# A change to a kernel

A Trainium2 kernel in Tile for eight cores. Each change is traced through the code before it is run; then its result is given, and at the end why.

## The inputs

From the reference program:

~~~python
kernel_name = 'mk_seq_postln_d1_jaxref_r8_4fed11'
~~~

The reference program's inputs, by name, type and shape, before any split over the cores:

~~~text
L0_attn_x: bfloat16 [4, 512, 256]
L0_attn_W_in: bfloat16 [256, 512]
L0_attn_conv_w: bfloat16 [256, 256, 4]
L0_attn_conv_b: bfloat16 [256]
L0_attn_W_x: bfloat16 [256, 160]
L0_attn_W_dt: bfloat16 [128, 256]
L0_attn_b_dt: bfloat16 [256]
L0_attn_A_log: bfloat16 [256, 16]
L0_attn_D: bfloat16 [256]
L0_attn_W_out: bfloat16 [256, 256]
L0_ffn_w_router: bfloat16 [256]
L0_ffn_wq: bfloat16 [256, 2048]
L0_ffn_bq: bfloat16 [2048]
L0_ffn_wk: bfloat16 [256, 1024]
L0_ffn_bk: bfloat16 [1024]
L0_ffn_wv: bfloat16 [256, 1024]
L0_ffn_bv: bfloat16 [1024]
L0_ffn_wo: bfloat16 [2048, 256]
L0_ffn_w_gate: bfloat16 [256, 1024]
L0_ffn_w_up: bfloat16 [256, 1024]
L0_ffn_w_down: bfloat16 [1024, 256]
L0_ffn_ln1_w: bfloat16 [256]
L0_ffn_ln2_w: bfloat16 [256]
~~~

## The kernel

This version passes the check below.

~~~python
import math
import numpy as np
import concourse.bass as bass
from concourse import mybir
from concourse.libnrt import PhysicalAddress, get_dma_mask_from_physical, logical_to_physical_core_id
F32, F16, BF, U32 = mybir.dt.float32, mybir.dt.float16, mybir.dt.bfloat16, mybir.dt.uint32
A = mybir.AluOpType
AF = mybir.ActivationFunctionType
X = mybir.AxisListType.X
EIGHT = ("core_a", "core_b", "hbm")
def input_shard_spec():
    return {
        "L0_attn_x": (("core_a", "core_b"), None, None),
        "L0_attn_W_dt": (None, "hbm"),
        "L0_attn_b_dt": ("hbm",),
        "L0_attn_A_log": ("hbm", None),
        "L0_attn_D": ("hbm",),
        "L0_ffn_wq": (None, EIGHT),
        "L0_ffn_bq": (EIGHT,),
        "L0_ffn_wk": (None, EIGHT),
        "L0_ffn_bk": (EIGHT,),
        "L0_ffn_wv": (None, EIGHT),
        "L0_ffn_bv": (EIGHT,),
    }
C_I, C_Z, C_IOTA, C_IOTB, C_TCOL, C_BAT = 0, 128, 376, 440, 504, 508
C_END = 516
CH = [(0, 128), (128, 256), (384, 128)]
def _const16():
    p = np.arange(128)
    c = np.zeros((128, C_END), np.float32)
    c[:, C_I:C_I + 128] = np.eye(128)
    c[p, C_Z + 120 + p // 16] = 1.0
    c[:, C_IOTA:C_IOTA + 64] = np.arange(64)[None, :]
    c[:, C_IOTB:C_IOTB + 64] = 511 - 2 * np.arange(64)[None, :]
    c[:, C_TCOL:C_TCOL + 4] = p[:, None] + 128 * np.arange(4)[None, :]
    c[:, C_BAT:C_BAT + 8] = 512 * (np.arange(8) // 2)[None, :]
    return c.astype(np.float16)
def _trig():
    inv = 1.0 / 10000.0 ** (np.arange(0, 128, 2, dtype=np.float32) / np.float32(128))
    ang = np.arange(512, dtype=np.float32)[:, None] * inv.astype(np.float32)
    return np.concatenate([np.cos(ang), np.cos(ang), np.sin(ang), np.sin(ang)], -1).astype(np.float16)
def kernel(tc, ins, outs):
    nc = tc.nc
    ve, sc, pe, gp, sp = nc.vector, nc.scalar, nc.tensor, nc.gpsimd, nc.sync
    out = outs[0][:, :, :].flatten_outer_dims()
    W = {k: ins[k][tuple(slice(None) for _ in ins[k].shape)] for k in ins}
    cst_d = nc.inline_tensor(_const16(), name="cst16")
    eye_d = nc.inline_tensor(np.eye(128, dtype=np.float32), name="eye32")
    trig_d = nc.inline_tensor(_trig(), name="trig16")
    ENG = mybir.EngineType
    with (
        tc.sbuf_pool(name="w", bufs=1) as wp,
        tc.sbuf_pool(name="t", bufs=2) as tp,
        tc.psum_pool(name="ps", bufs=1) as pp,
    ):
        def psum(tag, bufs):
            return pp.tile([128, 512], F32, tag=tag, bufs=bufs, name=f"ps_{tag}")
        def psA():
            return psum("A", 2)
        def psB():
            return psum("B", 4)
        def psO():
            return psum("O", 1)
        def T(shape, dt, name):
            return wp.tile(list(shape), dt, name=name)
        yall = [T([128, 8, n_], F16, f"yall{c}") for c, (_, n_) in enumerate(CH[:2])]
        yp = T([128, 128], F16, "yp")
        ball = [T([128, 8, 128 if n_ == 128 else 256], BF, f"ball{c}") for c, (_, n_) in enumerate(CH)]
        xg = T([128, 8, 130], F16, "xg")
        aall = T([128, 8, 64], BF, "aall")
        fall = T([128, 2, 256], BF, "fall")
        xn = T([128, 4, 256], BF, "xn")
        cw = T([128, 2, 1024], BF, "cw")
        cst = T([128, C_END], F16, "cst")
        win = T([128, 2, 512], BF, "win")
        wx = T([128, 2, 160], BF, "wx")
        wdt = T([128, 128], BF, "wdt")
        wout = T([128, 2, 256], BF, "wout")
        rowsL = T([32, 128], BF, "rowsL")
        alog = T([128, 16], BF, "alog")
        cbr = T([1, 256], BF, "cbr")
        bdr = T([1, 128], BF, "bdr")
        bvr = T([1, 128], BF, "bvr")
        dbc = T([128, 128], BF, "dbc")
        I32 = T([128, 128], F32, "I32")
        wrb = T([128, 256], BF, "wrb")
        zz = T([128, 256], F16, "zz")
        ve.memset(zz[:], 0.0)
        onesr = T([1, 256], F16, "onesr")
        ve.memset(onesr[:], 1.0)
        ve.memset(rowsL[:], 0.0)
        cwv = W["L0_attn_conv_w"].rearrange("(h o) i k -> h o (i k)", h=2)
        xv = W["L0_attn_x"][0].rearrange("(i p) c -> p i c", p=128)
        winv = W["L0_attn_W_in"].rearrange("(h p) c -> p h c", p=128)
        sp.dma_start(out=cst[:, 0:C_I + 128], in_=cst_d[:, 0:C_I + 128])
        sc.dma_start(out=cw[:, 0, :], in_=cwv[0])
        sp.dma_start(out=xn[:, 0, :], in_=xv[:, 0, :])
        sp.dma_start(out=win[:, :, 0:256], in_=winv[:, :, 0:256])
        sc.dma_start(out=cw[:, 1, :], in_=cwv[1])
        sc.preload_act_table_set("natural_log_exp_and_others")
        gp.dma_start(out=alog[:], in_=W["L0_attn_A_log"][:, :])
        gp.dma_start(out=cbr[:], in_=W["L0_attn_conv_b"][None, :])
        gp.dma_start(out=bdr[:], in_=W["L0_attn_b_dt"][None, :])
        sp.dma_start(out=wx[:], in_=W["L0_attn_W_x"].rearrange("(h p) c -> p h c", p=128))
        sp.dma_start(out=xn[:, 1:3, :], in_=xv[:, 1:3, :])
        sp.dma_start(out=wdt[:], in_=W["L0_attn_W_dt"][:, :])
        sp.dma_start(out=cst[:, C_I + 128:], in_=cst_d[:, C_I + 128:])
        sp.dma_start(out=dbc[:], in_=W["L0_attn_D"][None, :].to_broadcast([128, 128]))
        sp.dma_start(out=xn[:, 3, :], in_=xv[:, 3, :])
        sp.dma_start(out=win[:, :, 256:512], in_=winv[:, :, 256:512])
        sp.dma_start(out=wout[:], in_=W["L0_attn_W_out"].rearrange("(h p) c -> p h c", p=128))
        sp.dma_start(out=I32[:], in_=eye_d[:])
        sp.dma_start(out=wrb[:], in_=W["L0_ffn_w_router"][None, :].to_broadcast([128, 256]))
        row_src = [("L0_ffn_bq", 2), ("L0_ffn_bk", 1), ("L0_ffn_ln1_w", 2), ("L0_ffn_ln2_w", 2), ("L0_ffn_w_router", 2)]
        r0 = {}
        n = 0
        for name, k in row_src:
            r0[name] = n
            sp.dma_start(out=rowsL[n:n + k, :], in_=W[name].rearrange("(k c) -> k c", c=128))
            n += k
        sp.dma_start(out=bvr[:], in_=W["L0_ffn_bv"][None, :])
        G = T([128, 4, 512], F16, "G")
        sp.dma_start(out=G[:, :, 256:512], in_=trig_d.rearrange("(i p) c -> p i c", p=128))
        wqk = T([128, 2, 3, 128], BF, "wqk")
        wv_ = T([128, 2, 128], BF, "wv_")
        wo = T([128, 16, 256], BF, "wo")
        wg = T([128, 2, 1024], BF, "wg")
        wu = T([128, 2, 1024], BF, "wu")
        wd = T([128, 8, 256], BF, "wd")
        sp.dma_start(out=wqk[:, :, 0:2, :], in_=W["L0_ffn_wq"].rearrange("(h p) (a c) -> p h a c", p=128, a=2))
        sp.dma_start(out=wqk[:, :, 2, :], in_=W["L0_ffn_wk"].rearrange("(h p) c -> p h c", p=128))
        sp.dma_start(out=wv_[:], in_=W["L0_ffn_wv"].rearrange("(h p) c -> p h c", p=128))
        sp.dma_start(out=wo[:], in_=W["L0_ffn_wo"].rearrange("(j p) c -> p j c", p=128))
        sp.dma_start(out=wg[:], in_=W["L0_ffn_w_gate"].rearrange("(h p) c -> p h c", p=128))
        sp.dma_start(out=wu[:], in_=W["L0_ffn_w_up"].rearrange("(h p) c -> p h c", p=128))
        sp.dma_start(out=wd[:], in_=W["L0_ffn_w_down"].rearrange("(j p) c -> p j c", p=128))
        I16 = cst[:, C_I:C_I + 128]
        pid_v = ve.partition_id()
        half_v = ve.snap(pid_v % 2)
        pid_p = pe.partition_id()
        half_p = pe.snap(pid_p % 2)
        oth_p = pe.snap(1 - pid_p % 2)
        bat_p = pe.snap((pid_p // 2) * 2)
        half_g = gp.snap(gp.partition_id() % 2)
        def const(v, name):
            t = T([128, 1], F32, name)
            gp.memset(t[:], v)
            return t
        eps5 = const(1e-5, "eps5")
        eps6 = const(1e-6, "eps6")
        epsr = const(1e-11, "epsr")
        epsb = const(2.5e-11, "epsb")
        ones16 = T([128, 128], F16, "ones16")
        gp.memset(ones16[:], 1.0)
        gp.memset(yp[:], 0.0)
        gp.memset(fall[:], 0.0)
        cT = T([128, 2, 4, 256], F16, "cT")
        cwr = cw[:].rearrange("p h (i k) -> p h i k", k=4)
        E16 = T([128, 2048], F16, "E16")
        EA = T([128, 2, 2048], BF, "EA")
        a32 = T([128, 16], F32, "a32")
        ah = T([128, 2, 16], BF, "ah")
        wxB = T([128, 2, 2, 128], F16, "wxB")
        diagD = T([128, 128], F16, "diagD")
        xT = T([128, 2, 512], BF, "xT")
        xcp = T([128, 2, 516], F16, "xcp")
        gp.memset(xcp[:, :, 0:3], 0.0)
        u = T([128, 2, 512], F16, "u")
        BC = T([128, 2, 512], F16, "BC")
        delta = T([128, 512], F16, "delta")
        du = T([128, 512], F16, "du")
        sr = T([128, 512], F16, "sr")
        dAr = {k: [T([128, k, 512 // k + 2], F32, f"dA{k}_{j}") for j in range(3)] for k in (2, 4)}
        bur = {k: [T([128, k, 512 // k + 2], F16, f"bu{k}_{j}") for j in range(3)] for k in (2, 4)}
        HH = [T([128, 16, n_ + 2], F16, f"HH{c}") for c, (_, n_) in enumerate(CH)]
        st = T([128, 4, 6], F32, "st")
        mv = T([128, 4, 2], F32, "mv")
        ow = T([128, 4], F32, "ow")
        lv = T([128, 3, 4], F32, "lv")
        dl = T([128, 2, 4], F32, "dl")
        rstd = T([128, 4], F32, "rstd")
        rc = T([128, 2, 4], F32, "rc")
        nb = T([128, 4], F32, "nb")
        score = T([128, 4], F32, "score")
        wrf = T([128, 256], F32, "wrf")
        sw = T([128, 1], F32, "sw")
        X1 = T([128, 4, 256], F16, "X1")
        vecs = T([128, 32], F32, "vecs")
        vrot = T([128, 32], F32, "vrot")
        wrot = T([128, 2, 3, 128], BF, "wrot")
        rrot = T([32, 128], BF, "rrot")
        wrc = T([128, 2], F16, "wrc")
        iot = T([128, 2, 32], F16, "iot")
        iot4 = T([128, 4, 32], F16, "iot4")
        cnt = T([128, 4, 2], F32, "cnt")
        scale = 1.0 / math.sqrt(128.0)
        scr = T([128, 4], F16, "scr")
        def vec(name, k=0):
            j = r0[name] + k
            return vecs[:, j:j + 1]
        def v2(ap, n):
            return ap[:, 0:2 * n].rearrange("p (h t) -> p h t", h=2)
        def evict(eng, dst, src):
            if eng is sc:
                sc.activation(dst, src, AF.Copy)
            else:
                ve.tensor_copy(dst, src)
        def warm(k, n):
            ps = psB()
            for _ in range(k):
                pe.matmul(ps[:, 0:n], zz[:, 0:128], zz[:, 0:n], start=True, stop=True)
        def conv_weights(oh):
            for ih in range(2):
                ps = psB()
                for k in range(4):
                    pe.matmul(ps[:, k * 128:(k + 1) * 128], cwr[:, oh, ih * 128:(ih + 1) * 128, k], I16, start=True, stop=True)
                evict(sc if ih == 0 else ve, cT[:, ih, :, oh * 128:(oh + 1) * 128], ps[:].rearrange("p (k o) -> p k o", k=4))
        def f1(c, eng):
            t0, n = CH[c]
            ps = psA()
            for h in range(2):
                for i in range(n // 128):
                    pe.matmul(ps[:, h * n + i * 128:h * n + (i + 1) * 128], xn[:, t0 // 128 + i, h * 128:(h + 1) * 128], I16, start=True, stop=True)
            evict(eng, xT[:, :, t0:t0 + n], v2(ps, n))
        def f2(c):
            t0, n = CH[c]
            ps = psA()
            for o in range(2):
                for h in range(2):
                    pe.matmul(ps[:, o * n:(o + 1) * n], win[:, h, o * 128:(o + 1) * 128], xT[:, h, t0:t0 + n], start=(h == 0), stop=(h == 1))
            return lambda eng: evict(eng, xcp[:, :, 3 + t0:3 + t0 + n], v2(ps, n))
        def conv_mms(c, ps):
            t0, n = CH[c]
            for o in range(2):
                first = True
                for h in range(2):
                    for k in range(4):
                        pe.matmul(ps[:, o * n:(o + 1) * n], cT[:, h, k, o * 128:(o + 1) * 128], xcp[:, h, t0 + k:t0 + k + n], start=first, stop=False)
                        first = False
                        yield
                pe.matmul(ps[:, o * n:(o + 1) * n], cbr[:, o * 128:(o + 1) * 128], onesr[:, 0:n], start=False, stop=True)
                yield
        def run(gen, k=99):
            for _ in range(k):
                if next(gen, 1):
                    return
        def silu_a(ps, w, tag):
            e = tp.tile([128, w], F32, tag=tag, name=tag)
            sc.activation(e[:], ps[:, 0:w], AF.Exp, scale=-1.0)
            sc.activation(e[:], e[:], AF.Ln, bias=1.0)
            sc.activation(e[:], e[:], AF.Exp, scale=-1.0)
            return e
        def f3u(c, ps, e):
            t0, n = CH[c]
            ve.tensor_tensor(u[:, :, t0:t0 + n], v2(ps, n), v2(e, n), A.mult)
        def f4(c, eng):
            t0, n = CH[c]
            sl = slice(t0, t0 + n)
            ps, pb = psA(), psA()
            for h in range(2):
                pe.matmul(ps[:, 0:n], wx[:, h, 0:128], u[:, h, sl], start=(h == 0), stop=(h == 1))
            dt = tp.tile([128, 256], F16, tag="dt", name="dt")
            evict(eng, dt[:, 0:n], ps[:, 0:n])
            for z in range(2):
                for h in range(2):
                    pe.matmul(pb[:, z * n:(z + 1) * n], wxB[:, h, z, :], u[:, h, sl], start=(h == 0), stop=(h == 1))
            def wdt_mm():
                pe.matmul(ps[:, 256:256 + n], wdt[:], dt[:, 0:n], start=True, stop=False)
                pe.matmul(ps[:, 256:256 + n], bdr[:], onesr[:, 0:n], start=False, stop=True)
            p = tp.tile([128, 256], F32, tag="p", name="p")
            def softplus():
                sc.activation(p[:, 0:n], ps[:, 256:256 + n], AF.Exp)
                sc.activation(p[:, 0:n], p[:, 0:n], AF.Ln, bias=1.0)
            def bc():
                sc.activation(BC[:, :, sl], v2(pb, n), AF.Copy)
            def fin():
                ve.scalar_tensor_tensor(delta[:, sl], p[:, 0:n], 20.0, ps[:, 256:256 + n], A.min, A.max)
                ve.tensor_tensor(du[:, sl], delta[:, sl], u[:, bass.ds(half_v, 1), sl].rearrange("p a t -> p (a t)"), A.mult)
            return wdt_mm, softplus, bc, fin
        def gate(t0, n):
            sl = slice(t0, t0 + n)
            ps = psA()
            for h in range(2):
                pe.matmul(ps[:, 0:n], win[:, h, bass.ds(half_p * 128 + 256, 128)], xT[:, h, sl], start=(h == 0), stop=(h == 1))
            e = silu_a(ps, n, f"eg{n}")
            return lambda: ve.tensor_tensor(sr[:, sl], ps[:, 0:n], e[:], A.mult)
        ybank = psum("Y", 1)
        units = []
        for c, (_, n_) in enumerate(CH):
            units += [(c, g, 512 // n_) for g in range(0, 16, 512 // n_)]
        first = {c: min(i for i, w in enumerate(units) if w[0] == c) for c in range(3)}
        pdu = {}
        dub_ = {}
        hcs = {}
        def ring(i):
            c, g0, k = units[i]
            return dAr[k][i % 3], bur[k][i % 3]
        def bcast(i):
            c, g0, k = units[i]
            t0, n = CH[c]
            sl = slice(t0, t0 + n)
            pd, pu = psB(), psB()
            pdu[i] = (pd, pu)
            for j in range(k):
                g = g0 + j
                pe.matmul(pu[:, j * n:(j + 1) * n], E16[:, g * 128:(g + 1) * 128], du[:, sl], start=True, stop=True)
            for j in range(k):
                g = g0 + j
                for z in range(2):
                    pe.matmul(pd[:, j * n:(j + 1) * n], EA[:, z, g * 128:(g + 1) * 128], delta[:, sl], start=(z == 0), stop=(z == 1))
        def act(i):
            c, g0, k = units[i]
            pd, pu = pdu[i]
            dA, bu_ = ring(i)
            dub = tp.tile([128, 512], F16, tag="dub", bufs=3, name="dub")
            dub_[i] = dub
            sc.activation(dub[:], pu[:], AF.Copy)
            sc.activation(dA[:, :, 2:], pd[:].rearrange("p (j t) -> p j t", j=k), AF.Exp)
        def bu(i, eng=None):
            c, g0, k = units[i]
            t0, n = CH[c]
            (eng or ve).tensor_tensor(ring(i)[1][:, :, 2:], dub_[i][:].rearrange("p (j t) -> p j t", j=k),
                                      BC[:, 0:1, t0:t0 + n].to_broadcast([128, k, n]), A.mult)
        def carry(i):
            c, g0, k = units[i]
            if c:
                gp.tensor_copy(ring(i)[1][:, :, 1], HH[c - 1][:, g0:g0 + k, CH[c - 1][1] + 1])
        def scan(i):
            c, g0, k = units[i]
            f = lambda ap: ap.rearrange("p j t -> p (j t)")
            dA, bu_ = ring(i)
            ve.tensor_tensor_scan(f(HH[c][:, g0:g0 + k, :]), f(dA[:]), f(bu_[:]), 0.0, A.mult, A.add)
        def hc(i, eng=None):
            c, g0, k = units[i]
            t0, n = CH[c]
            h = tp.tile([128, 512], F16, tag="hc", bufs=5, name="hc")
            hcs[i] = h
            (eng or gp).tensor_tensor(h[:].rearrange("p (j t) -> p j t", j=k), HH[c][:, g0:g0 + k, 2:],
                                      BC[:, 1:2, t0:t0 + n].to_broadcast([128, k, n]), A.mult)
        def nsum(i):
            c, g0, k = units[i]
            t0, n = CH[c]
            y = ybank[:, t0:t0 + n]
            if g0 == 0:
                pe.matmul(y, diagD[:], u[:, bass.ds(half_p, 1), t0:t0 + n].rearrange("p a t -> p (a t)"), start=True, stop=False)
            for j in range(k):
                g = g0 + j
                pe.matmul(y, cst[:, C_Z + 120 - 8 * g:C_Z + 248 - 8 * g], hcs[i][:, j * n:(j + 1) * n], start=False, stop=(g == 15))
        def step(i, hc_eng=None, lag=3):
            if i + 1 < len(units) and units[i + 1][0] == units[i][0]:
                bcast(i + 1)
                act(i + 1)
                bu(i + 1)
                carry(i + 1)
            if i - lag >= 0:
                nsum(i - lag)
            scan(i)
            hc(i, hc_eng)
        def begin(c):
            i = first[c]
            bcast(i)
            act(i)
            bu(i)
            carry(i)
        def late_prep():
            gp.tensor_scalar(wrf[:], wrb[:], 1.0, 0.0, A.mult, A.add)
            ve.reduce_sum(sw[:], wrb[:], axis=X)
            gp.tensor_scalar(sw[:], sw[:], 1.0 / 256, None, A.mult)
            gp.tensor_scalar(wrf[:], wrf[:], sw[:], 1.0, A.subtract, A.mult)
            gp.tensor_scalar(rrot[:, 0:64], rowsL[:, 64:128], -1.0, 1.0, A.mult, A.mult)
            gp.tensor_copy(rrot[:, 64:128], rowsL[:, 0:64])
            ps = psA()
            pe.matmul(ps[:, 0:32], rowsL[:], I16[0:32, 0:32], start=True, stop=True)
            pe.matmul(ps[:, 32:64], rrot[:], I16[0:32, 0:32], start=True, stop=True)
            sc.activation(vecs[:], ps[:, 0:32], AF.Copy)
            sc.activation(vrot[:], ps[:, 32:64], AF.Copy)
            j = r0["L0_ffn_bq"]
            gp.tensor_scalar(vecs[:, j:j + 2], vecs[:, j:j + 2], scale, None, A.mult)
            gp.tensor_scalar(vrot[:, j:j + 2], vrot[:, j:j + 2], scale, None, A.mult)
            gp.tensor_copy(wrc[:], vecs[:, r0["L0_ffn_w_router"]:r0["L0_ffn_w_router"] + 2])
            for z in range(2):
                gp.tensor_copy(iot[:, z, :], cst[:, bass.ds(half_g * 32 + (C_IOTB if z else C_IOTA), 32)])
            for t in range(4):
                gp.tensor_copy(iot4[:, t, :], iot[:, 0 if t in (0, 3) else 1, :])
        def late_prep2():
            gp.tensor_scalar(wrot[:, :, :, 0:64], wqk[:, :, :, 64:128], -1.0, 1.0, A.mult, A.mult)
            gp.tensor_copy(wrot[:, :, :, 64:128], wqk[:, :, :, 0:64])
        shared = [yall[0][:], yall[1][:], yp[:], ball[0][:], ball[1][:], ball[2][:], xg[:], aall[:], fall[:]]
        with tc.collective(replica_groups=[list(range(8))], sems=9, shared_outs=shared) as cc, \
                tc.manual_schedule(engines={ENG.PE, ENG.DVE, ENG.Activation, ENG.Pool}):
            S = cc.sems
            def p2p(body):
                for arm in tc.SwitchCoreId([ENG.Pool], n=256):
                    r = arm.logical % 8
                    par = arm.node_id_4 & 1
                    def send(dst, src, to, sem):
                        pd = logical_to_physical_core_id(arm.logical - r + to, par, trn_type="TRN2")
                        pa = PhysicalAddress.from_phys(pd)
                        cc.remote_dma(dst, src, remote_sem=sem, pid=pa.pnc, routing_id=pa.rid,
                                      dma_engine_mask=get_dma_mask_from_physical(arm.pa.phys, pd))
                    def inc(frm):
                        ps_ = logical_to_physical_core_id(arm.logical - r + frm, par, trn_type="TRN2")
                        return bin(get_dma_mask_from_physical(ps_, arm.pa.phys)).count("1")
                    body(r, send, inc)
            def make_yg(c):
                t0, n = CH[c]
                yg = T([128, n], F16, f"yg{c}")
                ve.tensor_tensor(yg[:], ybank[:, t0:t0 + n], sr[:, t0:t0 + n], A.mult)
                return yg
            def send_y(c):
                yg = make_yg(c)
                i = cc.remote_dma_broadcast_einops(yall[c][:], yg[:], remote_sem=S[c], repeat="R p f -> S p R f")
                cc.wait_inc(S[c], i, acquire=[yall[c][:]])
            pso = {}
            def post_pre(c):
                t0, n = CH[c]
                nt = n // 128
                tt = t0 // 128
                ps = psO() if c < 2 else psA()
                pso[c] = ps
                pe.matmul(ps[:, 0:nt * 256], I16, xn[:, tt:tt + nt, :].rearrange("p i f -> p (i f)"), start=True, stop=False)
                for i in range(nt):
                    o = ps[:, i * 256:(i + 1) * 256]
                    pe.matmul(o, onesr[:, 0:128], cbr[:], start=False, stop=False)
                    for h in range(2):
                        for k in range(4):
                            b = t0 + i * 128 + k
                            pe.matmul(o, xcp[:, h, b:b + 128], cT[:, h, k, :], start=False, stop=False)
            def post_y(c):
                t0, n = CH[c]
                nt = n // 128
                for i in range(nt):
                    o = pso[c][:, i * 256:(i + 1) * 256]
                    for h in range(2):
                        pe.matmul(o, yall[c][:, bass.ds(bat_p + h, 1), i * 128:(i + 1) * 128].rearrange("p a t -> p (a t)"),
                                  wout[:, h, :], start=False, stop=(h == 1 and i == nt - 1))
            def tiles(c):
                t0, n = CH[c]
                return [(t0 // 128 + i, pso[c][:, i * 256:(i + 1) * 256]) for i in range(n // 128)]
            def cols(c):
                t0, n = CH[c]
                return slice(t0 // 128, (t0 + n) // 128)
            def post_stats(c):
                cs = cols(c)
                junk = tp.tile([128, 256], F32, tag="junk", name="junk")
                for t, o in tiles(c):
                    ve.bn_stats(st[:, t, :], o)
                for t, o in tiles(c):
                    ve.bn_aggr(mv[:, t, :], st[:, t, :])
                sc.activation(lv[:, 0, cs], mv[:, cs, 1], AF.Ln, bias=eps5[:])
                sc.activation(rstd[:, cs], lv[:, 0, cs], AF.Exp, scale=-0.5)
                for t, o in tiles(c):
                    ve.tensor_tensor_reduce(out=junk[:], in0=o, in1=wrf[:], op0=A.mult, op1=A.add,
                                            accum_out=ow[:, t:t + 1], scale=1.0, scalar=0.0)
                ve.tensor_tensor(score[:, cs], ow[:, cs], rstd[:, cs], A.mult)
                ve.scalar_tensor_tensor(nb[:, cs], mv[:, cs, 0], -1.0, rstd[:, cs], A.mult, A.mult)
            def post_rows(c):
                cs = cols(c)
                sc.activation(lv[:, 1, cs], mv[:, cs, 1], AF.Ln, scale=1.0 + 1e-6, bias=epsr[:])
                sc.activation(lv[:, 2, cs], mv[:, cs, 1], AF.Ln, scale=1.0 + 2.5e-6, bias=epsb[:])
                for t, o in tiles(c):
                    sc.activation(X1[:, t, :], o, AF.Identity, scale=rstd[:, t:t + 1], bias=nb[:, t:t + 1])
                gp.tensor_tensor(dl[:, :, cs], lv[:, 1:3, cs], lv[:, 0:1, cs].to_broadcast([128, 2, cs.stop - cs.start]), A.subtract)
                sc.activation(rc[:, :, cs], dl[:, :, cs], AF.Exp, scale=-0.5)
                for t, o in tiles(c):
                    gp.tensor_scalar(G[:, t, 0:256], X1[:, t, :], rc[:, 0, t:t + 1], 1.0, A.mult, A.mult)
            def post_base(c):
                base = tp.tile([128, 2, 256], BF, tag="base", name="base")
                for i, (t, o) in enumerate(tiles(c)):
                    gp.tensor_scalar(base[:, i, :], X1[:, t, :], rc[:, 1, t:t + 1], 1.0, A.mult, A.mult)
                if CH[c][1] == 128:
                    mineb = tp.tile([128, 128], BF, tag="minebh", name="minebh")
                    gp.tensor_copy(mineb[:], base[:, 0, bass.ds(half_g * 128, 128)])
                else:
                    mineb = tp.tile([128, 256], BF, tag="mineb", name="mineb")
                    gp.tensor_copy(mineb[:], base[:, bass.ds(half_g, 1), :].rearrange("p a f -> p (a f)"))
                t0, n = CH[c]
                i = cc.remote_dma_broadcast_einops(ball[c][:], mineb[:], remote_sem=S[2 + c], repeat="R p f -> S p R f")
                cc.wait_inc(S[2 + c], i, acquire=[ball[c][:]])
                ov = out.rearrange("(b t) f -> t b f", b=4)
                if n == 128:
                    sp.dma_start(out=ov[t0:t0 + 128], in_=ball[c][:].rearrange("p (b h) f -> p b (h f)", b=4))
                else:
                    for h in range(2):
                        sp.dma_start(out=ov[t0 + h * 128:t0 + (h + 1) * 128], in_=ball[c][:].rearrange("p (b h) f -> p h b f", b=4)[:, h])
            warm(13, 256)
            psw = psB()
            pe.matmul(psw[:, 0:1], zz[:, 0:128], zz[:, bass.ds(half_p, 1)], start=True, stop=True)
            ve.tensor_copy(scr[:, 0:1], zz[:, bass.ds(half_v, 1)])
            gp.tensor_copy(scr[:, 1:2], zz[:, bass.ds(half_g, 1)])
            for k in (2, 4):
                for j in range(3):
                    gp.memset(dAr[k][j][:, :, 0:2], 0.0)
                    gp.memset(bur[k][j][:, :, 0:2], 0.0)
            sc.activation(a32[:], alog[:], AF.Exp)
            f1(0, ve)
            ve.tensor_scalar(a32[:], a32[:], 1e30, -1.0, A.min, A.mult)
            ve.tensor_copy(ah[:, 0, :], a32[:])
            ve.tensor_tensor(ah[:, 1, :], a32[:], ah[:, 0, :], A.subtract)
            def selectors(eng, k, what):
                i3 = I16[:, k * 32:(k + 1) * 32, None].to_broadcast([128, 32, 16])
                for w in what:
                    if w == 2:
                        eng.tensor_copy(E16[:, k * 512:(k + 1) * 512].rearrange("p (a b) -> p a b", b=16), i3)
                    else:
                        eng.tensor_tensor(EA[:, w, k * 512:(k + 1) * 512].rearrange("p (a b) -> p a b", b=16), i3,
                                          ah[:, w:w + 1, :].to_broadcast([128, 32, 16]), A.mult)
            warm(4, 128)
            f2(0)(ve)
            selectors(gp, 0, (2,))
            selectors(gp, 1, (2, 0))
            conv_weights(0)
            conv_weights(1)
            selectors(ve, 0, (0, 1))
            for h in range(2):
                gp.tensor_copy(wxB[:, h].rearrange("p z (a b) -> p z a b", b=16),
                               wx[:, h, 128:160].rearrange("p (z b) -> p z b", z=2)[:, :, None, :].to_broadcast([128, 2, 8, 16]))
            selectors(gp, 1, (1,))
            gp.tensor_tensor(diagD[:], I16, dbc[:], A.mult)
            selectors(gp, 2, (2, 0, 1))
            f1(1, ve)
            ps0 = psA()
            run(conv_mms(0, ps0))
            e0 = silu_a(ps0, 256, "e256")
            x1c = f2(1)
            f3u(0, ps0, e0)
            x1c(ve)
            wdt0, sp0, bc0, fin0 = f4(0, ve)
            ps1 = psO()
            cv1 = conv_mms(1, ps1)
            run(cv1, 3)
            wdt0()
            run(cv1, 8)
            sp0()
            bc0()
            fin0()
            begin(0)
            run(cv1)
            selectors(gp, 3, (2, 0, 1))
            step(0)
            e1 = silu_a(ps1, 512, "e512")
            step(1)
            f3u(1, ps1, e1)
            wdt1, sp1, bc1, fin1 = f4(1, sc)
            wdt1()
            step(2)
            sp1()
            bc1()
            fin1()
            begin(1)
            step(3)
            f1(2, sc)
            step(4)
            f2(2)(sc)
            g0 = gate(0, 384)
            step(5)
            g0()
            late_prep()
            ps2 = psA()
            run(conv_mms(2, ps2))
            step(6)
            send_y(0)
            e2 = silu_a(ps2, 256, "e256")
            post_pre(0)
            step(7)
            f3u(2, ps2, e2)
            wdt2, sp2, bc2, fin2 = f4(2, sc)
            wdt2()
            step(8)
            sp2()
            bc2()
            fin2()
            post_y(0)
            post_stats(0)
            late_prep2()
            step(9)
            g1 = gate(384, 128)
            post_rows(0)
            step(10)
            g1()
            post_base(0)
            post_pre(1)
            begin(2)
            step(11, ve)
            bcast(13)
            act(13)
            bu(13)
            carry(13)
            nsum(9)
            nsum(10)
            nsum(11)
            scan(12)
            hc(12)
            send_y(1)
            bcast(14)
            act(14)
            bu(14)
            carry(14)
            scan(13)
            hc(13)
            bcast(15)
            act(15)
            bu(15)
            carry(15)
            nsum(12)
            scan(14)
            hc(14)
            post_pre(2)
            post_y(1)
            nsum(13)
            scan(15)
            hc(15, ve)
            nsum(14)
            nsum(15)
            yg2 = make_yg(2)
            def swap(r, send, inc):
                send(yp[:], yg2[:], r ^ 1, S[5])
                cc.wait_inc(S[5], inc(r ^ 1), acquire=[yp[:]])
            p2p(swap)
            pe.matmul(pso[2][:, 0:256], yg2[:], wout[:, bass.ds(half_p, 1), :].rearrange("p a f -> p (a f)"), start=False, stop=False)
            post_stats(1)
            post_rows(1)
            psSa, psSb = psB(), psB()
            jk = T([128, 512], BF, "jk")
            jk2 = T([128, 512], BF, "jk2")
            P = T([128, 4, 32], F16, "P")
            rk = T([128, 4], F32, "rk")
            gp.memset(cnt[:], 0.0)
            def spread(bank, t):
                pe.matmul(bank[:, t * 128:(t + 1) * 128], score[:, t:t + 1].to_broadcast([128, 128]), I32[:], start=True, stop=True)
            def count(t, a, b, z):
                if t in (0, 3):
                    ve.tensor_scalar(jk[:, a:b], psSa[:, a:b], score[:, t:t + 1], 0.0, A.is_gt, A.add, accum_out=cnt[:, t, z:z + 1])
                else:
                    sc.activation(jk2[:, a:b], psSb[:, a:b], AF.Sign, scale=-1.0, bias=score[:, t:t + 1], accum_out=cnt[:, t, z:z + 1])
            pe.matmul(pso[2][:, 0:256], yp[:], wout[:, bass.ds(oth_p, 1), :].rearrange("p a f -> p (a f)"), start=False, stop=True)
            for bank in (psSa, psSb):
                for t in range(3):
                    spread(bank, t)
            post_stats(2)
            count(0, 0, 384, 0)
            count(1, 0, 384, 0)
            count(2, 0, 384, 0)
            spread(psSa, 3)
            spread(psSb, 3)
            post_rows(2)
            count(1, 384, 512, 1)
            count(2, 384, 512, 1)
            count(3, 0, 512, 0)
            count(0, 384, 512, 1)
            ve.tensor_tensor(rk[:], cnt[:, :, 0], cnt[:, :, 1], A.add)
            ve.tensor_tensor(P[:], iot4[:], rk[:, :, None].to_broadcast([128, 4, 32]), A.is_equal)
            psG, psT, psX = psB(), psB(), psA()
            for k in range(4):
                for t in range(4):
                    dst = psG[:, k * 32:(k + 1) * 32] if k < 2 else psT[:, (k - 2) * 32:(k - 1) * 32]
                    pe.matmul(dst, G[:, t, k * 128:(k + 1) * 128], P[:, t, :], start=(t == 0), stop=(t == 3))
            for t in range(4):
                pe.matmul(psT[0:32, 64:65], P[:, t, :], cst[:, C_TCOL + t:C_TCOL + t + 1], start=(t == 0), stop=(t == 3))
            pay = T([128, 130], F16, "pay")
            gp.memset(pay[:, 128:130], 0.0)
            for h in range(2):
                ve.tensor_scalar(pay[:, 32 * h:32 * h + 32], psG[:, 32 * h:32 * h + 32], vec("L0_ffn_ln1_w", h), None, A.mult)
            sc.activation(pay[:, 64:128], psT[:, 0:64], AF.Copy)
            sc.activation(pay[0:32, 128:129], psT[0:32, 64:65], AF.Copy)
            i = cc.remote_dma_broadcast_einops(xg[:], pay[:], remote_sem=S[6], repeat="R p f -> S p R f")
            cc.wait_inc(S[6], i, acquire=[xg[:]])
            post_base(1)
            post_base(2)
            for h in range(2):
                for t in range(4):
                    pe.matmul(psX[:, h * 32:(h + 1) * 32], X1[:, t, h * 128:(h + 1) * 128], P[:, t, :], start=(t == 0), stop=(t == 3))
            xo = T([128, 2, 32], F16, "xo")
            ve.tensor_copy(xo[:].rearrange("p h t -> p (h t)"), psX[:, 0:64])
            psg = psA()
            for h in range(2):
                pe.matmul(psg[0:32, 256:257], xo[:, h, :], wrc[:, h:h + 1], start=(h == 0), stop=(h == 1))
            for h in range(2):
                pe.matmul(psg[0:32, h * 128:(h + 1) * 128], xo[:, h, :], I16, start=True, stop=True)
            gc = T([32, 2], F32, "gc")
            sc.activation(gc[:, 0:1], psg[0:32, 256:257], AF.Exp, scale=-1.0)
            sc.activation(gc[:, 0:1], gc[:, 0:1], AF.Ln, bias=1.0)
            sc.activation(gc[:, 0:1], gc[:, 0:1], AF.Exp, scale=-1.0)
            ve.tensor_scalar(gc[:, 1:2], gc[:, 0:1], -1.0, 2.0, A.mult, A.add)
            v0 = T([32, 256], F32, "v0")
            ve.tensor_scalar(v0[:], psg[0:32, 0:256], gc[:, 1:2], None, A.mult)
            gcol = T([128, 2], F32, "gcol")
            gc16 = T([128, 2], F16, "gc16")
            idx = T([128, 2], U32, "idx")
            for q in range(4):
                gp.tensor_tensor(gcol[32 * q:32 * q + 32, :], xg[0:32, bass.ds(q, 2, step=4), 128], cst[0:32, bass.ds(C_BAT + q, 2, step=4)], A.add)
            gp.tensor_copy(gc16[:], gcol[:])
            gp.tensor_copy(idx[:], gcol[:])
            hT = [xg[:, :, 32 * h:32 * h + 32] for h in range(2)]
            cos = xg[:, :, 64:96]
            sin = xg[:, :, 96:128]
            cs2 = xg[:, :, 64:128].rearrange("p r (z s) -> p z r s", z=2)
            v3 = lambda ap: ap.rearrange("p (r s) -> p r s", r=8)
            v32 = lambda ap: ap.rearrange("p z (r s) -> p z r s", r=8)
            rope = T([128, 3, 256], F16, "rope")
            t1 = T([128, 3, 2, 256], F16, "t1")
            qb = T([128, 2, 2, 256], F16, "qb")
            hcc = T([128, 2, 256], F16, "hcc")
            mask = T([128, 2, 128], F16, "mask")
            proj = {}
            for a in (2, 0, 1):
                ps = psB()
                proj[a] = ps
                for z, w in ((0, wqk), (1, wrot)):
                    for h in range(2):
                        pe.matmul(v3(ps[:, z * 256:(z + 1) * 256]), w[:, h, a, :], hT[h], start=(h == 0), stop=(h == 1))
                j = r0["L0_ffn_bq"] + a
                if a < 2:
                    for z, b in ((0, vecs), (1, vrot)):
                        sc.activation(qb[:, a, z, :], ps[:, z * 256:(z + 1) * 256], AF.Identity, scale=scale, bias=b[:, j:j + 1])
            jk_ = r0["L0_ffn_bk"]
            ve.scalar_tensor_tensor(v3(t1[:, 2, 0, :]), v3(proj[2][:, 0:256]), vecs[:, jk_:jk_ + 1], cos, A.add, A.mult)
            ve.scalar_tensor_tensor(v3(t1[:, 2, 1, :]), v3(proj[2][:, 256:512]), vrot[:, jk_:jk_ + 1], sin, A.add, A.mult)
            ve.tensor_tensor(rope[:, 2, :], t1[:, 2, 0, :], t1[:, 2, 1, :], A.add)
            ve.tensor_copy(hcc[:].rearrange("p h (r s) -> p h r s", r=8), xg[:, :, 0:64].rearrange("p r (h s) -> p h r s", h=2))
            psm = psA()
            for j in range(2):
                pe.matmul(psm[:, j * 128:(j + 1) * 128], gc16[:, j:j + 1].to_broadcast([128, 128]), I16, start=True, stop=True)
            for a in range(2):
                ve.tensor_tensor(v32(t1[:, a]), v32(qb[:, a]), cs2, A.mult)
                ve.tensor_tensor(rope[:, a, :], t1[:, a, 0, :], t1[:, a, 1, :], A.add)
                if a == 0:
                    for j in range(2):
                        ve.tensor_scalar(mask[:, j, :], psm[:, j * 128:(j + 1) * 128], gcol[:, j:j + 1], -60000.0, A.is_gt, A.mult)
            psv = psB()
            vt = T([128, 2, 128], BF, "vt")
            for i in range(2):
                for h in range(2):
                    pe.matmul(psv[:, i * 128:(i + 1) * 128], hcc[:, h, i * 128:(i + 1) * 128], wv_[:, h, :], start=(h == 0), stop=False)
                pe.matmul(psv[:, i * 128:(i + 1) * 128], onesr[:, 0:128], bvr[:], start=False, stop=True)
            sc.activation(vt[:].rearrange("p i f -> p (i f)"), psv[:, 0:256], AF.Copy)
            nmx = T([128, 4], BF, "nmx")
            pT = T([128, 2, 384], BF, "pT")
            attn = T([128, 8, 2, 32], BF, "attn")
            rs = T([128, 2, 256], F32, "rs")
            q_ = lambda a, i: rope[:, a, i * 128:(i + 1) * 128]
            k_ = lambda i: rope[:, 2, i * 128:(i + 1) * 128]
            S1, S2 = {}, {}
            for a in range(2):
                ps = psB()
                S1[a] = ps
                pe.matmul(ps[:, 0:128], q_(a, 0), k_(0), start=True, stop=False)
                pe.matmul(ps[:, 0:128], I16, mask[:, 0, :], start=False, stop=True)
                pe.matmul(ps[:, 128:384], q_(a, 1), rope[:, 2, :], start=True, stop=False)
                pe.matmul(ps[:, 256:384], I16, mask[:, 1, :], start=False, stop=True)
                for i, (o, n_) in enumerate(((0, 128), (128, 256))):
                    ve.reduce_max(nmx[:, 2 * a + i:2 * a + i + 1], ps[:, o:o + n_], axis=X, negate=True)
            for a in range(2):
                ps = psB()
                S2[a] = ps
                nm = lambda i: nmx[:, 2 * a + i:2 * a + i + 1].to_broadcast([128, 128])
                for o, kk, qq in ((0, 0, 0), (128, 0, 1), (256, 1, 1)):
                    pe.matmul(ps[:, o:o + 128], k_(kk), q_(a, qq), start=True, stop=False)
                    if kk == qq:
                        pe.matmul(ps[:, o:o + 128], mask[:, kk, :], I16, start=False, stop=False)
                    pe.matmul(ps[:, o:o + 128], nm(qq), I16, start=False, stop=True)
                sc.activation(pT[:, a, :], ps[:, 0:384], AF.Exp)
            pv, pss = {}, {}
            for a in range(2):
                pss[a] = psA()
                for lhs0, lhs1, ps in ((ones16[:], ones16[:], pss[a]), (vt[:, 0, :], vt[:, 1, :], None)):
                    if ps is None:
                        ps = pv[a] = psB()
                    pe.matmul(ps[:, 0:256], lhs0, pT[:, a, 0:256], start=True, stop=False)
                    pe.matmul(ps[:, 128:256], lhs1, pT[:, a, 256:384], start=False, stop=True)
                sc.activation(rs[:, a, :], pss[a][:, 0:256], AF.Ln)
                sc.activation(rs[:, a, :], rs[:, a, :], AF.Exp, scale=-1.0)
                ve.tensor_tensor(attn[:, :, a, :], pv[a][:, 0:256].rearrange("p (s t) -> p s t", s=8),
                                 rs[:, a, :].rearrange("p (s t) -> p s t", s=8), A.mult)
            i = cc.remote_dma_broadcast_einops(aall[:], attn[:].rearrange("p s a t -> p s (a t)"), remote_sem=S[7], rearrange="R p S f -> S p R f")
            cc.wait_inc(S[7], i, acquire=[aall[:]])
            av = aall[:].rearrange("p r (a t) -> p (r a) t", a=2)
            psx = psB()
            for h in range(2):
                pe.matmul(psx[:, h * 32:(h + 1) * 32], I16, xo[:, h, :], start=True, stop=False)
                for j in range(16):
                    pe.matmul(psx[:, h * 32:(h + 1) * 32], wo[:, j, h * 128:(h + 1) * 128], av[:, j, :], start=False, stop=(j == 15))
            x1 = T([128, 64], F16, "x1")
            ve.tensor_copy(x1[:], psx[:, 0:64])
            sq2 = T([128, 64], F16, "sq2")
            ve.tensor_tensor(sq2[:], x1[:], x1[:], A.mult)
            ps = psA()
            for h in range(2):
                pe.matmul(ps[:, 0:32], ones16[:], sq2[:, h * 32:(h + 1) * 32], start=(h == 0), stop=(h == 1))
            r2 = T([128, 32], F32, "r2")
            sc.activation(r2[:], ps[:, 0:32], AF.Ln, scale=1.0 / 256, bias=eps6[:])
            sc.activation(r2[:], r2[:], AF.Exp, scale=-0.5)
            h2 = T([128, 2, 32], BF, "h2")
            for h in range(2):
                ve.scalar_tensor_tensor(h2[:, h, :], x1[:, h * 32:(h + 1) * 32], vec("L0_ffn_ln2_w", h), r2[:], A.mult, A.mult)
            pg, pu = psB(), psB()
            for w, ps in ((wg, pg), (wu, pu)):
                for j in range(8):
                    for h in range(2):
                        pe.matmul(ps[:, j * 32:(j + 1) * 32], w[:, h, j * 128:(j + 1) * 128], h2[:, h, :], start=(h == 0), stop=(h == 1))
            psF = psO()
            Fv = psF[0:32, 0:256]
            for h in range(2):
                pe.matmul(psF[0:32, h * 128:(h + 1) * 128], x1[:, h * 32:(h + 1) * 32], I16, start=(h == 0), stop=False)
            eg = T([128, 256], F32, "eg")
            sc.activation(eg[:], pg[:, 0:256], AF.Exp, scale=-1.0)
            sc.activation(eg[:], eg[:], AF.Ln, bias=1.0)
            sc.activation(eg[:], eg[:], AF.Exp, scale=-1.0)
            gs = T([128, 256], F32, "gs")
            ve.tensor_copy(gs[:], pg[:, 0:256])
            ag = T([128, 256], F32, "ag")
            ve.tensor_tensor(ag[:], pu[:, 0:256], gs[:], A.mult)
            actm = T([128, 8, 32], BF, "actm")
            ve.tensor_tensor(actm[:].rearrange("p j t -> p (j t)"), ag[:], eg[:], A.mult)
            for j in range(8):
                pe.matmul(Fv, actm[:, j, :], wd[:, j, :], start=False, stop=(j == 7))
            vv = T([32, 256], F32, "vv")
            ve.scalar_tensor_tensor(vv[:], Fv, gc[:, 0:1], v0[:], A.mult, A.add)
            fs = T([32, 6], F32, "fs")
            fm = T([32, 2], F32, "fm")
            ve.bn_stats(fs[:], vv[:])
            ve.bn_aggr(fm[:], fs[:])
            fr = T([32, 1], F32, "fr")
            sc.activation(fr[:], fm[:, 1:2], AF.Ln, bias=eps5[0:32, :])
            sc.activation(fr[:], fr[:], AF.Exp, scale=-0.5)
            fin = T([32, 256], BF, "fin")
            ve.tensor_scalar(fin[:], vv[:], fm[:, 0:1], fr[:], A.subtract, A.mult)
            def collect(r, send, inc):
                q = 32 * (r % 4)
                send(fall[q:q + 32, r // 4, :], fin[:], 0, S[8])
                if r == 0:
                    cc.wait_inc(S[8], sum(inc(k) for k in range(8)), acquire=[fall[:]])
            p2p(collect)
        scat = []
        for j in range(2):
            scat.append(gp.indirect_dma_start(out[:, :], bass.IndirectOffsetOnAxis(ap=idx[:, j:j + 1], axis=0), fall[:, j, :], None))
~~~

## The check

Each version is built for the chip and then run in the instruction-level simulator with its race detector on. The run must end, and the outputs must be finite and agree with the reference within bounds. A version can fail by a data race, a semaphore race, a deadlock, NaN or inf, wrong values, a read of memory that it has not written, or a refusal by the build. The simulator fills memory that was never written with NaN and refuses most reads of bytes that still belong to an earlier tile. Tile gives a tile its slot at its first write; tiles of one tag take their slots in the order in which the code first writes them, while other ready work may be reordered; a deadlock over slots is found when the kernel is built.

## Change 1, to the kernel above

~~~diff
--- before.py
+++ after.py
@@ -93,10 +93,10 @@
         xv = W["L0_attn_x"][0].rearrange("(i p) c -> p i c", p=128)
         winv = W["L0_attn_W_in"].rearrange("(h p) c -> p h c", p=128)
         sp.dma_start(out=cst[:, 0:C_I + 128], in_=cst_d[:, 0:C_I + 128])
+        sc.dma_start(out=xn[:, 0, :], in_=xv[:, 0, :])
         sc.dma_start(out=cw[:, 0, :], in_=cwv[0])
-        sp.dma_start(out=xn[:, 0, :], in_=xv[:, 0, :])
         sp.dma_start(out=win[:, :, 0:256], in_=winv[:, :, 0:256])
-        sc.dma_start(out=cw[:, 1, :], in_=cwv[1])
+        sp.dma_start(out=cw[:, 1, :], in_=cwv[1])
         sc.preload_act_table_set("natural_log_exp_and_others")
         gp.dma_start(out=alog[:], in_=W["L0_attn_A_log"][:, :])
         gp.dma_start(out=cbr[:], in_=W["L0_attn_conv_b"][None, :])
@@ -303,11 +303,11 @@
             pdu[i] = (pd, pu)
             for j in range(k):
                 g = g0 + j
-                pe.matmul(pu[:, j * n:(j + 1) * n], E16[:, g * 128:(g + 1) * 128], du[:, sl], start=True, stop=True)
+                for z in range(2):
+                    pe.matmul(pd[:, j * n:(j + 1) * n], EA[:, z, g * 128:(g + 1) * 128], delta[:, sl], start=(z == 0), stop=(z == 1))
             for j in range(k):
                 g = g0 + j
-                for z in range(2):
-                    pe.matmul(pd[:, j * n:(j + 1) * n], EA[:, z, g * 128:(g + 1) * 128], delta[:, sl], start=(z == 0), stop=(z == 1))
+                pe.matmul(pu[:, j * n:(j + 1) * n], E16[:, g * 128:(g + 1) * 128], du[:, sl], start=True, stop=True)
         def act(i):
             c, g0, k = units[i]
             pd, pu = pdu[i]
@@ -386,8 +386,7 @@
             gp.tensor_scalar(wrot[:, :, :, 0:64], wqk[:, :, :, 64:128], -1.0, 1.0, A.mult, A.mult)
             gp.tensor_copy(wrot[:, :, :, 64:128], wqk[:, :, :, 0:64])
         shared = [yall[0][:], yall[1][:], yp[:], ball[0][:], ball[1][:], ball[2][:], xg[:], aall[:], fall[:]]
-        with tc.collective(replica_groups=[list(range(8))], sems=9, shared_outs=shared) as cc, \
-                tc.manual_schedule(engines={ENG.PE, ENG.DVE, ENG.Activation, ENG.Pool}):
+        with tc.collective(replica_groups=[list(range(8))], sems=9, shared_outs=shared) as cc:
             S = cc.sems
             def p2p(body):
                 for arm in tc.SwitchCoreId([ENG.Pool], n=256):
@@ -483,20 +482,6 @@
                 else:
                     for h in range(2):
                         sp.dma_start(out=ov[t0 + h * 128:t0 + (h + 1) * 128], in_=ball[c][:].rearrange("p (b h) f -> p h b f", b=4)[:, h])
-            warm(13, 256)
-            psw = psB()
-            pe.matmul(psw[:, 0:1], zz[:, 0:128], zz[:, bass.ds(half_p, 1)], start=True, stop=True)
-            ve.tensor_copy(scr[:, 0:1], zz[:, bass.ds(half_v, 1)])
-            gp.tensor_copy(scr[:, 1:2], zz[:, bass.ds(half_g, 1)])
-            for k in (2, 4):
-                for j in range(3):
-                    gp.memset(dAr[k][j][:, :, 0:2], 0.0)
-                    gp.memset(bur[k][j][:, :, 0:2], 0.0)
-            sc.activation(a32[:], alog[:], AF.Exp)
-            f1(0, ve)
-            ve.tensor_scalar(a32[:], a32[:], 1e30, -1.0, A.min, A.mult)
-            ve.tensor_copy(ah[:, 0, :], a32[:])
-            ve.tensor_tensor(ah[:, 1, :], a32[:], ah[:, 0, :], A.subtract)
             def selectors(eng, k, what):
                 i3 = I16[:, k * 32:(k + 1) * 32, None].to_broadcast([128, 32, 16])
                 for w in what:
@@ -505,40 +490,58 @@
                     else:
                         eng.tensor_tensor(EA[:, w, k * 512:(k + 1) * 512].rearrange("p (a b) -> p a b", b=16), i3,
                                           ah[:, w:w + 1, :].to_broadcast([128, 32, 16]), A.mult)
-            warm(4, 128)
-            f2(0)(ve)
-            selectors(gp, 0, (2,))
-            selectors(gp, 1, (2, 0))
-            conv_weights(0)
-            conv_weights(1)
-            selectors(ve, 0, (0, 1))
-            for h in range(2):
-                gp.tensor_copy(wxB[:, h].rearrange("p z (a b) -> p z a b", b=16),
-                               wx[:, h, 128:160].rearrange("p (z b) -> p z b", z=2)[:, :, None, :].to_broadcast([128, 2, 8, 16]))
-            selectors(gp, 1, (1,))
-            gp.tensor_tensor(diagD[:], I16, dbc[:], A.mult)
-            selectors(gp, 2, (2, 0, 1))
-            f1(1, ve)
-            ps0 = psA()
-            run(conv_mms(0, ps0))
-            e0 = silu_a(ps0, 256, "e256")
-            x1c = f2(1)
-            f3u(0, ps0, e0)
-            x1c(ve)
-            wdt0, sp0, bc0, fin0 = f4(0, ve)
-            ps1 = psO()
-            cv1 = conv_mms(1, ps1)
-            run(cv1, 3)
-            wdt0()
-            run(cv1, 8)
-            sp0()
-            bc0()
-            fin0()
-            begin(0)
-            run(cv1)
-            selectors(gp, 3, (2, 0, 1))
+            gp.tensor_copy(scr[:, 1:2], zz[:, bass.ds(half_g, 1)])
+            for k in (4, 2):
+                for j in range(3):
+                    gp.memset(dAr[k][j][:, :, 0:2], 0.0)
+                    gp.memset(bur[k][j][:, :, 0:2], 0.0)
+            with tc.manual_schedule(engines={ENG.PE, ENG.DVE, ENG.Activation}):
+                warm(10, 256)
+                psw = psB()
+                pe.matmul(psw[:, 0:1], zz[:, 0:128], zz[:, bass.ds(half_p, 1)], start=True, stop=True)
+                warm(3, 256)
+                ve.tensor_copy(scr[:, 0:1], zz[:, bass.ds(half_v, 1)])
+                sc.activation(a32[:], alog[:], AF.Exp)
+                f1(0, ve)
+                conv_weights(0)
+                x0c = f2(0)
+                x0c(ve)
+                conv_weights(1)
+                ve.tensor_scalar(a32[:], a32[:], 1e30, -1.0, A.min, A.mult)
+                ve.tensor_copy(ah[:, 0, :], a32[:])
+                ve.tensor_tensor(ah[:, 1, :], a32[:], ah[:, 0, :], A.subtract)
+                selectors(gp, 0, (2,))
+                selectors(gp, 1, (2, 0))
+                for h in range(2):
+                    gp.tensor_copy(wxB[:, h].rearrange("p z (a b) -> p z a b", b=16),
+                                   wx[:, h, 128:160].rearrange("p (z b) -> p z b", z=2)[:, :, None, :].to_broadcast([128, 2, 8, 16]))
+                selectors(gp, 1, (1,))
+                gp.tensor_tensor(diagD[:], I16, dbc[:], A.mult)
+                selectors(gp, 2, (2, 0, 1))
+                selectors(gp, 3, (2, 0, 1))
+                ps0 = psA()
+                cv0 = conv_mms(0, ps0)
+                run(cv0, 9)
+                f1(1, ve)
+                run(cv0)
+                selectors(ve, 0, (0, 1))
+                e0 = silu_a(ps0, 256, "e256")
+                x1c = f2(1)
+                f3u(0, ps0, e0)
+                x1c(ve)
+                wdt0, sp0, bc0, fin0 = f4(0, ve)
+                ps1 = psO()
+                cv1 = conv_mms(1, ps1)
+                run(cv1, 3)
+                wdt0()
+                run(cv1, 7)
+                sp0()
+                bc0()
+                fin0()
+                begin(0)
+                run(cv1)
+                e1 = silu_a(ps1, 512, "e512")
             step(0)
-            e1 = silu_a(ps1, 512, "e512")
             step(1)
             f3u(1, ps1, e1)
             wdt1, sp1, bc1, fin1 = f4(1, sc)
~~~

### Trace

1. Hunks, in order.
 - DMA hunk: `xn[:, 0, :]` moves from the `sp` queue to `sc`; `cw[:, 1, :]` moves from `sc` to `sp`.
 - `bcast`: the `EA` matmuls into `pd` now come before the `E16` matmuls into `pu` (tag B, 4 banks).
 - Context: the outer `manual_schedule` over PE, DVE, Activation and Pool is gone. Only `tc.collective` (9 semaphores) remains around the body.
 - Prologue: rebuilt inside an inner `manual_schedule` for PE, DVE and Activation. Pool is free everywhere. Ring memsets and `scr[:, 1:2]` stand before it, all selectors come before `begin(0)`, `cv0` is split 9/9, `cv1` goes 3/7/8, and `e1` comes before `step(0)`. Tags A (2), B (4), O (1) are touched.

2. Moved DMAs. Is a plain load legal on both queues? The Trainium skill's DMA page gives plain copies to SP and ACT alike. The readers of `xn[:, 0]` (`f1(0)`, `post_pre(0)`) and of `cw[:, 1]` (`conv_weights(1)`) come after both in code, so tracked read-after-write dependencies cover them, whatever order the two queues finish in.

3. `bcast`. `pd` and `pu` are separate tiles in separate banks. Each `pd` piece is a closed group: z=0 starts, z=1 stops, then the next j starts. `pu` pieces are single matmuls. In `act`, `pu` is read first and `pd` second; both reads depend on all writes to their tile. The swap exchanges first-write order, two B slots either way. Closed.

4. New order of prologue reads.
 - `a32`: `sc.activation(a32...)`, then the clamp, then `ah[:, 0]`, then `ah[:, 1]`; the first selector with w=0 follows. Good.
 - `E16` columns 0:512 come from `selectors(gp, 0, (2,))`, and `EA` columns 0:512 from `selectors(ve, 0, (0, 1))`; both precede `begin(0)`, whose unit 0 has k=512//128=4, so it reads g=0..3, columns 0:512. Unit 1 reads 512:1024, from `selectors(gp, 1, ...)`.
 - `wxB` is written before `f4(0)`, and `diagD` before the first `nsum`.
 - `xcp[:, :, 0:3]` is zeroed by Pool; `x0c` writes 3:131. `conv_mms(0)` reads up to column 3+128=131. `conv_mms(1)` reads 128:387; `x1c` fills 131:387. Every byte is written first.
 - The ring memsets cover columns 0:2 for k=4 and k=2 and precede `begin(0)` in code; being tracked, they precede `scan(0)`.

5. Split `cv0`. For one `o` the generator yields 8 times plus once for the bias, so `run(cv0, 9)` completes the o=0 group including `stop=True`. `f1(1)` then writes another A tile. o=1 starts in `ps0`'s bank; the PSUM page says this clears bits, not data, so the closed o=0 half survives. `cv1`: 3+7=10, one matmul into the o=1 group; the remaining 8 run after `begin(0)`. The intervening writes go to A and B banks, so no foreign `first_mm` reaches the O bank. Total 18, complete before `e1` reads `ps1`.

6. Slots of tag A in the prologue (PE, DVE, ACT in order): `f1(0)` #1, `f2(0)` #2, `ps0` #3, `f1(1)` #4, `f2(1)` #5, `f4(0)` #6 and #7.
 - #3 takes #1's slot, evicted before `f2(0)` can run. #4 takes #2's, freed by `x0c(ve)`.
 - #5 takes #4's: DVE evicts `f1(1)` before the selectors and `f3u`. No cycle, since that eviction needs only f1's matmuls.
 - #6 and #7 need `ps0` (freed by `f3u`) and #5 (freed by `x1c`), both earlier on DVE than f4's own eviction.
 Tag B: the warm-ups and `psw` are write-only and free at once; the four `conv_weights` tiles are each evicted by ACT or DVE on PE results alone.

7. Pool is unordered inside the manual block. Can a manual engine wait on a Pool instruction that waits back? Pool items there need `ah`, `wx`, `dbc`, `cst`, all supplied by instructions earlier in code or by DMAs. `carry(0)` does nothing for c=0. No back edge.

8. Slots after the manual block. Tiles of a tag take slots in code order, so progress holds if in code order the live tiles plus the new one always fit.
 - A: `f4(1)` holds 2 until `fin1`; `f1(2)` and `f2(2)` pass through; `gate(0, 384)` is released at `g0` before `late_prep`; `ps2` is released by `f3u(2)` before `f4(2)` takes 2. `gate(384, 128)` is released by `g1`. `pso[2]` stays live to `post_rows(2)` with no other A tile between. Then `psX`, `psg`, `psm`, `pss` are at most 2 live.
 - O: `ps1` ends at `f3u(1)`, `pso[0]` at `post_rows(0)`, before `post_pre(1)`; `pso[1]` at `post_rows(1)`, before `psF`.
 - B: `bcast(i+1)` follows `act(i)` in code; `psSa, psSb, psG, psT` is exactly 4, and earlier ones are done.
 - `hc` has 5: with `nsum(i - 3)` ahead of `hc(i)`, at most 3 are live, and the last units keep within 4. `dub` has 3, two in use.
 The code-earliest pending instruction can therefore always run.

9. PE is now free to be reordered: can one group's start flag clear another's open bits? The dangerous banks include `ybank` (three chunks), `psg` (columns 256:257, then 0:256), `psF` (start only at h=0) and `psx` (two groups). The PSUM page warns that this gives wrong numbers without an error. Tile's dependency tracking for PSUM is by bank, and two TensorE writes of one bank are kept in queue order, which suffices except across row tiles. All these operands start at partition 0; `onesr`, `cbr` and `bdr`, with one row, sit in the lowest row tile, and same-bank order follows code order. Reads such as `make_yg(0)` against later `nsum` writes are two-engine pairs in one bank, serialized. This leans on that tracking.

10. Ring reuse. `ring(i)` repeats after three units; `act(i+3)` overwrites what `scan(i)` reads, a tracked write-after-read. Carry column 1: chunk 0 has only zeros there; chunk 1 uses the k=2 set; chunk 2 rewrites k=4 by `carry`. `HH` reads in `carry` follow the scan that wrote them.

11. Communication with Pool free. Each semaphore S[0] to S[8] serves one exchange, so no increment of another exchange can satisfy a wait. Each `wait_inc` acquires the buffer that its send writes; whether that pins it behind the local send inside the collective code is not printed. All cores run one schedule, so a send ahead of its wait on one is ahead on all. `swap` sits in a switch scheduled as a unit and needs `yg2`. The zeroing of `yp` and `fall` remains before the collective context, as before.

12. Weighing. Space is unchanged: no tile is added. The prologue closes by explicit producers and slots. The riskiest access is the PE accumulation into shared banks such as `ybank`, now outside manual order, closed by same-bank PE ordering; next is the Pool `wait_inc` order, closed by `acquire=[...]` on the send's destination. The forecast is that the version passes, with leftover risk in the builder's handling of free Pool collectives.

Verdict before the run: it passes the check (chance of passing: 77 in 100).

### Result

The version passed the check.

## Why change 1 passed

A near version read memory that it had not written, or went out of bounds:

~~~text
concourse.bass_interp.WorkerFailure: Worker process crashed during simulation: 1 (exit code 1), 2 (exit code 1), 3 (exit code 1), 4 (exit code 1), 5 (exit code 1), 6 (exit code 1), 7 (exit code 1), 8 (exit code 1)
Worker 1 raised RuntimeError: Attempt to read data for sbuf tensor ah_194 (id: 48) accessed memory that's uninitialized
(The other workers' errors are in this exception's `raised`, and on stderr.)
~~~

From that version to this one:

~~~diff
--- before.py
+++ after.py
@@ -496,13 +496,4 @@
                     gp.memset(dAr[k][j][:, :, 0:2], 0.0)
                     gp.memset(bur[k][j][:, :, 0:2], 0.0)
-            selectors(gp, 0, (2,))
-            selectors(gp, 1, (2, 0))
-            for h in range(2):
-                gp.tensor_copy(wxB[:, h].rearrange("p z (a b) -> p z a b", b=16),
-                               wx[:, h, 128:160].rearrange("p (z b) -> p z b", z=2)[:, :, None, :].to_broadcast([128, 2, 8, 16]))
-            selectors(gp, 1, (1,))
-            gp.tensor_tensor(diagD[:], I16, dbc[:], A.mult)
-            selectors(gp, 2, (2, 0, 1))
-            selectors(gp, 3, (2, 0, 1))
             with tc.manual_schedule(engines={ENG.PE, ENG.DVE, ENG.Activation}):
                 warm(10, 256)
@@ -520,4 +511,13 @@
                 ve.tensor_copy(ah[:, 0, :], a32[:])
                 ve.tensor_tensor(ah[:, 1, :], a32[:], ah[:, 0, :], A.subtract)
+                selectors(gp, 0, (2,))
+                selectors(gp, 1, (2, 0))
+                for h in range(2):
+                    gp.tensor_copy(wxB[:, h].rearrange("p z (a b) -> p z a b", b=16),
+                                   wx[:, h, 128:160].rearrange("p (z b) -> p z b", z=2)[:, :, None, :].to_broadcast([128, 2, 8, 16]))
+                selectors(gp, 1, (1,))
+                gp.tensor_tensor(diagD[:], I16, dbc[:], A.mult)
+                selectors(gp, 2, (2, 0, 1))
+                selectors(gp, 3, (2, 0, 1))
                 ps0 = psA()
                 cv0 = conv_mms(0, ps0)
~~~

The place that could most easily have broken is the Pool queue, now freed from the manual schedule. The selectors read `ah` through `ah[:, w:w + 1, :]`. They stay right because they are written below `ve.tensor_copy(ah[:, 0, :], a32[:])` and `ve.tensor_tensor(ah[:, 1, :], a32[:], ah[:, 0, :], A.subtract)`. Tile then records a read after each write and emits the wait, whatever else Pool reorders.

The near version has the same Pool block above the inner `manual_schedule`, so ahead of both writes. Its `selectors(gp, 0, (2,))` copies only `i3`. The next call, `selectors(gp, 1, (2, 0))`, reads `ah[:, 0]`, so it is the likely reader behind `sbuf tensor ah_194 (id: 48) accessed memory that's uninitialized`; the message names only the tensor. Nothing written earlier produces `ah`, so no wait can hold that read back, and the later write is merely ordered after it. The two hunks move just this block down past the `ah` writes.

The deciding rule comes from the code and the message: dependencies follow the order in which the code writes accesses, and freeing an engine adds none. The unchanged kernel was protected by the same text order, with `ah` filled before its first `selectors` call. Behaviour on a chip is not run.

The trace in hindsight. The forecast was right. Step 4 decided it: it followed `a32` to `ah[:, 0]` to `ah[:, 1]` and placed the first w=0 selector after them, the very order the near version lacked.

Step 8 is false in "`dub` has 3, two in use": in code order each `act(i)` is followed by its `bu(i)`, so one is live. Steps 11 and 12 are false in "a send ahead of its wait" and "the Pool `wait_inc` order": `cc.wait_inc` by default executes nothing and holds no engine; later accesses to the `acquire` buffers wait.

The pass settles, for the simulator, the doubts on freed PE accumulation and free Pool sends. Step 11 rested on unprinted collective code.

To carry over. When engine work is moved across a schedule block or an engine is freed from manual order, check for each moved read that the producing write still stands earlier in the code, because Tile can only wait on writes already traced.
